# A change to a kernel

A Trainium2 kernel in raw Bass. Each change is traced through the code before it is run; then its result is given, and at the end why.

## The inputs

From the reference program:

~~~python
kernel_name = 'mk_early_fusion_d1_tok_img1024_r4_b38cc3'
~~~

The reference program's inputs, by name, type and shape:

~~~text
x: float32 [64, 3, 64, 64]
txt: float32 [64, 128, 256]
L0_tok_W: float32 [256, 768]
L0_tok_b: float32 [256]
L0_tok_pos_emb: float32 [16, 256]
L0_attn_log_dt: float32 [256, 1]
L0_attn_inv_w_real: float32 [256, 16]
L0_attn_w_imaginary: float32 [256, 16]
L0_attn_B: float32 [256, 16, 2]
L0_attn_P: float32 [1, 256, 16, 2]
L0_attn_C: float32 [256, 16, 2]
L0_attn_D: float32 [256]
L0_ffn_attention_mask: float32 [4, 1, 1024, 1024]
L0_ffn_position_ids: int32 [4, 1024]
L0_ffn_router_w: float32 [256, 1]
L0_ffn_router_b: float32 [1]
L0_ffn_wq: float32 [256, 256]
L0_ffn_wk: float32 [256, 256]
L0_ffn_wv: float32 [256, 256]
L0_ffn_wo: float32 [256, 256]
L0_ffn_w1: float32 [256, 1024]
L0_ffn_w2: float32 [1024, 256]
L0_ffn_ln1: float32 [256]
L0_ffn_ln2: float32 [256]
~~~

## The kernel

This version passes the check below. Parts that the changes do not touch are left out, as marked.

~~~python
from contextlib import ExitStack
import numpy as np
import concourse.bass as bass
from concourse import mybir
F32 = mybir.dt.float32
F16 = mybir.dt.float16
BF16 = mybir.dt.bfloat16
I32 = mybir.dt.int32
U32 = mybir.dt.uint32
ALU = mybir.AluOpType
ACT = mybir.ActivationFunctionType
AX = mybir.AxisListType.X
P = 128
S = 64
TOK = 144
D = 256
POS = TOK // 2
CH = 8
NCH = POS // CH
KC = 768 // P
FR = S // 2 + 1
HG = 8
HF = D // HG
TCH = 16
NT = D // TCH
TRING = 3
UCH = 64
NU = D // UCH
QT = 4
NB = S // QT
GRP = 8
NGRP = D // GRP
CSLOT = 2
SIL = 3
KSEL = int(0.125 * TOK) - 1
SLOT = 32
HD = 16
HP = P // HD
FF = 1024
FC = FF // P
SG = 4
SQ = S // SG
NC = SQ * KSEL
NQ = S // 4
NBB = 4
LN_EPS = 1e-5
RMS_EPS = 1e-6
T_PEAK = 1024.0
X_GAIN = 64.0
NEG = -3.0e38
SKIP_ROW = 30000.0
RW_ACT = 4
PI_LOW = 3.1415925
TWO_PI = (6.28125, 0.0019350051879882812, float(2 * np.pi - 6.28125 - 0.0019350051879882812))
ORDER = [1, 2, 3, 0, 4, 5, 6, 7, 8]
def gemm_plan():
    plan = [("cs", s, i) for s in range(SG) for i in range(2)] + [("u", s, i) for s in range(SG) for i in range(2)]
    plan += [("mask", 0, 0)]
    def project(s):
        return ([("xt", s, i) for i in range(4)] + [(w, s, h) for h in range(2) for w in ("q", "qr", "k", "kr")]
                + [("v", s, i) for i in range(4)])
    def mlp(s):
        return ([("x2t", s, i) for i in range(4)] + [("h", s, i) for i in range(FC)] + [("y", s, i) for i in range(2)]
                + [("yt", s, i) for i in range(4)])
    plan += project(0)
    for s in range(SG):
        if s + 1 < SG:
            plan += project(s + 1)
        if s >= 1:
            plan += mlp(s - 1)
        plan += [("o", s, i) for i in range(4)]
    return plan + mlp(SG - 1)
BY_ACT = ("cs", "xt", "v", "x2t", "h")
def build(nc, a, out):
    with ExitStack() as ctx:
        def sb(name, shape, dt=F32):
            return ctx.enter_context(nc.sbuf_tensor(name, shape, dt))
        def sem(name):
            return ctx.enter_context(nc.semaphore(name))
        ctx.enter_context(nc.allow_non_contiguous_dma(reason="short rows of the kernel and of constants"))
        h1_rows = nc.dram_tensor("h1_rows", [S * TOK, D], F32, kind="Internal").ap()
        h0 = sb("h0", [P, POS, D])
        work = sb("work", [P, 24576])
        wbuf = sb("wbuf", [P, 20 * D])
        wsm = wbuf[:, 0:12 * D].rearrange("p (w c d) -> p w c d", w=6, c=2)
        w2 = wbuf[:, 12 * D:20 * D].rearrange("p (f d) -> p f d", f=FC)
        w1 = sb("w1", [P, 2, FF])
        ident = sb("ident", [P, P])
        st = sb("st", [P, POS, 6])
        vec = sb("vec", [P, 8, POS])
        small = sb("small", [P, 224])
        s4in = sb("s4in", [P, 9, HF])
        s4v = sb("s4v", [P, 14, HF])
        s4c = sb("s4c", [P, 2 * FR + HG])
        dft = sb("dft", [FR, 2 * S + 1])
        drow_full = sb("drow", [P, D + S + P])
        drow = drow_full[0:1]
        rwb = sb("rwb", [P, D])
        w1f = w1[:, :, :].rearrange("p a b -> p (a b)")
        V_S, V_D, V_Q, V_W, V_R, V_B, V_A, V_Z = range(8)
        wf = work[:, :]
        hn = wf[:, 0:18432].bitcast(F16).rearrange("p (c l j d) -> p c l j d", c=NCH, l=2, j=CH)
        hn32 = wf[:, 0:18432].rearrange("p (c j d) -> p c j d", c=NCH, j=CH)
        toep = wf[:, 18432:24576].bitcast(F16).rearrange("p (r t l c) -> p r t l c", r=TRING, t=P, l=2)
        stage = wbuf[:, 0:16 * D].bitcast(F16).rearrange("p (b x c) -> p b x c", b=UCH // TCH, c=TCH)
        img = wf[:, 18432:24576].rearrange("p (k n q) -> p k n q", k=KC, n=CH)
        junk4 = wf[:, 20448:22496].rearrange("p (j d) -> p j d", j=CH)
        wT = wsm[:, 0:3].rearrange("p a b d -> p (a b d)").rearrange("p (k d) -> p k d", k=KC)
        brow = wsm[:, 3, 0]
        posb = w2
        t32_even = w1f.rearrange("p (j d) -> p j d", j=CH)
        def sil(n):
            return w1f[:, (n % SIL) * GRP * POS:(n % SIL + 1) * GRP * POS]
        late = h0[:, 5 * CH:POS].rearrange("p j d -> p (j d)")
        rhsA = late[:, 0:2048].rearrange("p (f c e) -> p f c e", f=HF, c=8)
        rhsB = late[:, 2048:4096].rearrange("p (f c e) -> p f c e", f=HF, c=8)
        NE = HF * FR
# ... lines 118 to 145 left out
        ones_b = wf[0:S, 19968:20032].bitcast(BF16)
        hT = h0[:, 0:9].rearrange("p j d -> p (j d)")[:, 0:FC * NC].rearrange("p (f n) -> p f n", f=FC)
        yT = h0[:, 12:16].rearrange("p j d -> p (j d)").rearrange("p (h t i) -> p h t i", h=2, t=SQ)
        x2T = h0[:, 16:20].rearrange("p j d -> p (j d)").rearrange("p (c n) -> p c n", c=2)
# ... lines 150 to 152 left out
        def col(name, n=1):
            if name not in cols:
                cols[name] = sum(w for _, w in cols.values()), n
            o, w = cols[name]
            assert o + w <= 32
            return small[:, o:o + w]
        eps_ln, eps_rms, amax, kscale, yscale, am64, am1 = (
            col(x) for x in ("eps_ln", "eps_rms", "amax", "kscale", "yscale", "am64", "am1"))
        cst = col("cst", 5)
        own_head = col("own_head", HP)
# ... lines 163 to 174 left out
        ssq = s4v[:, 7, 0:16]
        ssq2 = s4v[:, 7, 16:32]
        rms1 = s4v[:, 9, 0:16]
        rms2 = s4v[:, 8, 0:16]
        rr2 = s4v[:, 8, 16:32]
        posi = small[:, 192:200].bitcast(I32)
        invf = small[:, 200:216]
        base = s4in[0:S].rearrange("p a b -> p (a b)")[:, 0:TOK]
        c_c, c_s, c_e = s4c[:, 0:FR], s4c[:, FR:2 * FR], s4c[:, 2 * FR:]
        psum = ctx.enter_context(nc.psum_tensor("psum", [P, 8, 512], F32))
        names = """const s4in rope img pos khl act_s4 dve x rhs q g k am amt amb emb embv var std nrm t32 hi lo
            tz rwprod rwdot conv built tba tbv sil addv addp wload w1load wready mload var3 std3 rows w72 wmov idx idxp idxr ind seldg oh
            tabf tabs tab tokload rvar rstd g1 ssq rms1 rms1r gemm evv eva qk kx sc pin pexp pt pv ot x1 ssq2 rms2 rms2r
            hrow h2row fin outc outd mbank h1out poolw""".split()
        s = {n: sem("s_" + n) for n in names}
        s_txt = [sem(f"s_txt{c}") for c in range(NCH)]
        s_scat = [sem(f"s_scat{g}") for g in range(SG)]
        s_gath = [sem(f"s_gath{q}") for q in range(NQ)]
        plan = gemm_plan()
        use_of = {u: n for n, u in enumerate(plan)}
        emptied = []
        for n, (what, _, _) in enumerate(plan):
            by = what in BY_ACT
            emptied.append((by, 1 + sum(1 for b, _ in emptied if b == by)))
# ... lines 199 to 203 left out
        def later_builds(n):
            m = 2 * NB + 2 * (n - 4)
            return (m, m + 1) if 2 * NB <= m < NU * NB else ()
        def early_builds(n):
            return range(6 * (n - 3), min(6 * (n - 2), 2 * NB)) if n >= 3 else ()
        def unit_kept(eng, u):
            for by in ("tba", "tbv"):
                count = max([c for b, c in toep_emptied[:(u + 1) * NB] if b == by] + [0])
                if count:
                    eng.wait_ge(s[by], count)
        def placed(eng, n):
            eng.wait_ge(s_toep[n % TRING], 32 * (n // TRING + 1))
        def keep_toep(eng, copy, m):
            u, k = divmod(m, NB)
            if u >= 2 and k < 2:
                for n in range(4 * (u - 2) + 1, 4 * (u - 2) + 4):
                    placed(eng, n)
            eng.wait_ge(s["built"], m + 1)
            h = slice(64 * (u % 2), 64 * (u % 2) + 64)
            copy(stage[h, :, k * 2 * QT:(k + 1) * 2 * QT, :].rearrange("p b x c -> p x b c"),
                 psum[h, 4 + m % 4, :].rearrange("p (x b c) -> p x b c", b=UCH // TCH, c=TCH)).then_inc(s[toep_emptied[m][0]], 1)
        def bank(u):
            return psum[:, 4 + use_of[u] % 4, :]
        def embedded(j):
            b = j // 2 if j < 4 else 2 + j // 2
            return psum[:, b, j % 2 * D:j % 2 * D + D]
        def pos_of(c):
            return slice(c * CH, c * CH + CH)
        def t32(n):
            return t32_even if n % 2 == 0 else hn32[:, ORDER[-1]]
        junk_a = drow_full[:, 0:D]
        junk_v = st[:, :, :].rearrange("p a b -> p (a b)")[:, 0:D]
        def row1(x, n):
            return x.rearrange("p (o d) -> p o d", o=1).to_broadcast([x.shape[0], n, x.shape[1]])
        def col1(x, n):
            return x.rearrange("p (f o) -> p f o", o=1).to_broadcast([x.shape[0], x.shape[1], n])
        def add_group(eng, n):
            x = h0[:, :, n * GRP:(n + 1) * GRP]
            return eng.tensor_tensor(x, x, sil(n).rearrange("p (c j) -> p j c", c=GRP), ALU.add)
        block = ctx.enter_context(nc.Block())
        @block.sync
        def _(sp):
# ... lines 246 to 254 left out
            def text(c):
                for g in range(2):
                    lo = (c - 1) * CH + 64 * g
                    sp.dma_start(h0[64 * g:64 * g + 64, pos_of(c), :], a["txt"][:, lo:lo + CH, :]).then_inc(s_txt[c], 16)
# ... lines 259 to 272 left out
            for n in range(NT):
# ... lines 274 to 278 left out
                for g in range(2):
                    h = slice(64 * (u % 2), 64 * (u % 2) + 64)
                    sp.dma_start(toep[64 * g:64 * g + 64, n % TRING, 64 * g:64 * g + 64],
                                 stage[h, k].rearrange("p (t l) c -> p t l c", l=2)).then_inc(s_toep[n % TRING], 16)
            rows = h1_rows.rearrange("(s t) d -> s t d", t=TOK)
            for half in range(2):
                d = slice(half * D // 2, (half + 1) * D // 2)
                sp.wait_ge(s["addv"], NGRP // 4 * (half + 1))
                sp.wait_ge(s["addp"], NGRP // 4 * (half + 1))
                for g in range(2):
                    h = slice(64 * g, 64 * g + 64)
                    sp.dma_start(rows[:, 8 * g:8 * g + 8, d], h0[h, 0:8, d]).then_inc(s["h1out"], 16)
                    sp.dma_start(rows[:, 16 + 64 * g:80 + 64 * g, d], h0[h, 8:POS, d]).then_inc(s["h1out"], 16)
# ... lines 292 to 310 left out
        def _(pe):
# ... lines 312 to 319 left out
            def embed(j):
                for k in range(KC):
                    ins = mm(embedded(j), img[:, k, j, :], wT[:, k, :], start=(k == 0), stop=(k == KC - 1))
                if j % 2:
                    ins.then_inc(s["emb"], 1)
# ... lines 325 to 339 left out
            def build(m):
                if m >= 4:
                    by, count = toep_emptied[m - 4]
                    pe.wait_ge(s[by], count)
                elif m == 0:
                    pe.wait_ge(s["embv"], CH // 2)
                u, k = divmod(m, NB)
                for i in range(QT):
                    t = k * QT + i
                    ins = mm(psum[64 * (u % 2):64 * (u % 2) + 64, 4 + m % 4, i * 2 * UCH:(i + 1) * 2 * UCH],
                             pick[:, S - 1 - t:2 * S - 1 - t], kp[:, :, u * UCH:(u + 1) * UCH], start=True, stop=True)
                ins.then_inc(s["built"], 1)
# ... lines 352 to 389 left out
            def begin(u):
                n = use_of[u]
                if n >= 4:
                    by, count = emptied[n - 4]
                    pe.wait_ge(s["eva"] if by else s["evv"], count)
                return bank(u)
            pe.wait_ge(s["oh"], 1)
            pe.wait_ge(s["tab"], 1)
            parts = [(bb * KSEL, (bb + 1) * KSEL, bb) for bb in range(NBB - 1)]
            for g in range(SG):
                for i in range(2):
                    o = begin(("cs", g, i))
                    for lo, hi, bb in (parts + [(3 * KSEL, NC, 3)] if g == 0 else [(0, NC, 3)]):
                        c = slice(g * NC + lo, g * NC + hi)
                        mm(o[:, lo:hi], tab[:, 0, bb, i, :], su[:, 0, c], start=True, stop=False)
                        ins = mm(o[:, lo:hi], tab[0:16, 1, bb, i, :], su[0:16, 1, c], start=False, stop=True)
                    ins.then_inc(s["gemm"], 1)
            pe.wait_ge(s["mload"], 32)
            for g in range(SG):
                for i in range(2):
                    o = begin(("u", g, i))
                    rows = P if i == 0 else TOK - P
                    for lo, hi, bb in (parts + [(3 * KSEL, NC, 3)] if g == 0 else [(0, NC, 3)]):
                        c = slice(g * NC + lo, g * NC + hi)
                        mm(o[0:rows, lo:hi], am[:, 0, bb, P * i:P * i + rows], su[:, 0, c], start=True, stop=False)
                        ins = mm(o[0:rows, lo:hi], am[0:16, 1, bb, P * i:P * i + rows], su[0:16, 1, c], start=False, stop=True)
                    ins.then_inc(s["gemm"], 1)
            o = begin(("mask", 0, 0))
            pe.wait_ge(s["mbank"], 1)
            pe.wait_ge(s["evv"], emptied[use_of[("u", SG - 1, 1)]][1])
            for t in range(S):
                c = slice(t * KSEL, (t + 1) * KSEL)
                b, q = t % 4, t // 4
                mm(o[32 * b:32 * b + KSEL, q * KSEL:(q + 1) * KSEL], su[:, 2, c], su[:, 0, c], start=True, stop=False)
                ins = mm(o[32 * b:32 * b + KSEL, q * KSEL:(q + 1) * KSEL], su[0:16, 3, c], su[0:16, 1, c], start=False, stop=True)
            ins.then_inc(s["gemm"], 1)
            def project(g):
                for i in range(4):
                    o = begin(("xt", g, i))
                    pe.wait_ge(s["hrow"], 4 * g + i + 1)
                    for c in range(2):
                        ins = pe.transpose(o[:, c * P:(c + 1) * P], hnr[:, i % 2, c * P:(c + 1) * P], ident[:, :])
                    ins.then_inc(s["gemm"], 1)
                pe.wait_ge(s["eva"], emptied[use_of[("xt", g, 3)]][1])
                if g == 0:
                    pe.wait_ge(s["wready"], 1)
                for h in range(2):
                    for w, name in ((0, "q"), (2, "qr"), (1, "k"), (3, "kr")):
                        o = begin((name, g, h))
                        for c in range(2):
                            x = xT[:, c, :].rearrange("p (t i) -> p t i", i=SLOT)[:, :, 0:KSEL]
                            ins = mm(o[:, 0:NC], wsm[:, w, c, h * P:(h + 1) * P], x, start=(c == 0), stop=(c == 1))
                        ins.then_inc(s["gemm"], 1)
                for i in range(4):
                    o = begin(("v", g, i))
                    for c in range(2):
                        ins = mm(o[:, 0:D], xT[:, c, i * P:(i + 1) * P], wsm[:, 4, c, :], start=(c == 0), stop=(c == 1))
                    ins.then_inc(s["gemm"], 1)
            def scores(g):
                pe.wait_ge(s["qk"], 2 * (g + 1))
                pe.wait_ge(s["kx"], 2 * (g + 1))
                if g >= 1:
                    pe.wait_ge(s["ot"], g)
                for q in range(4):
                    for h in range(2):
                        for b in range(4):
                            t = 4 * q + b
                            ins = mm(psum[32 * b:32 * b + 32, q, h * HP * KSEL:(h + 1) * HP * KSEL], qT[:, h, t, :],
                                     kx[:, h, t].rearrange("p e i -> p (e i)"), start=True, stop=True)
                ins.then_inc(s["sc"], 1)
            def attend(g):
                pe.wait_ge(s["pt"], g + 1)
                pe.wait_ge(s["eva"], emptied[use_of[("v", g, 3)]][1])
                for q in range(4):
                    for h in range(2):
                        for b in range(4):
                            for r in range(4):
                                ins = mm(psum[32 * r:32 * r + 32, b, (2 * q + h) * 34:(2 * q + h) * 34 + 34],
                                         vv[32 * b:32 * b + KSEL, g % 2, q, h * P + 32 * r:h * P + 32 * r + 32],
                                         prT[32 * b:32 * b + KSEL, q, HP * h + 2 * r:HP * h + 2 * r + 2, 0:KSEL], start=True, stop=True)
                ins.then_inc(s["pv"], 1)
            def merge(g):
                pe.wait_ge(s["ot"], g + 1)
                for i in range(4):
                    o = begin(("o", g, i))
                    for h in range(2):
                        ins = mm(o[:, 0:D], oT[:, i, h].rearrange("p b i -> p (b i)"), wsm[:, 5, h, :],
                                 start=(h == 0), stop=(h == 1))
                    ins.then_inc(s["gemm"], 1)
            def mlp(g):
                for i in range(4):
                    o = begin(("x2t", g, i))
                    pe.wait_ge(s["h2row"], 4 * g + i + 1)
                    for c in range(2):
                        ins = pe.transpose(o[:, c * P:(c + 1) * P], hnr2[:, i % 2, c * P:(c + 1) * P], ident[:, :])
                    ins.then_inc(s["gemm"], 1)
                pe.wait_ge(s["eva"], emptied[use_of[("x2t", g, 3)]][1])
                if g == 0:
                    pe.wait_ge(s["wready"], 2)
                for f in range(FC):
                    o = begin(("h", g, f))
                    for c in range(2):
                        x = x2T[:, c, :].rearrange("p (t i) -> p t i", i=SLOT)[:, :, 0:KSEL]
                        ins = mm(o[:, 0:NC], w1[:, c, f * P:(f + 1) * P], x, start=(c == 0), stop=(c == 1))
                    ins.then_inc(s["gemm"], 1)
                for h in range(2):
                    o = begin(("y", g, h))
                    for f in range(FC):
                        if h == 0:
                            pe.wait_ge(s["eva"], emptied[use_of[("h", g, f)]][1])
                        ins = mm(o[:, 0:NC], w2[:, f, h * P:(h + 1) * P], hT[:, f, :], start=(f == 0), stop=(f == FC - 1))
                    ins.then_inc(s["gemm"], 1)
                pe.wait_ge(s["evv"], emptied[use_of[("y", g, 1)]][1])
                for i in range(4):
                    o = begin(("yt", g, i))
                    for h in range(2):
                        ins = pe.transpose(o[:, h * P:(h + 1) * P], yT[:, h, 4 * i:4 * i + 4, :].rearrange("p t i -> p (t i)"),
                                           ident[:, :])
                    ins.then_inc(s["gemm"], 1)
            project(0)
            for g in range(SG):
                scores(g)
                if g + 1 < SG:
                    project(g + 1)
                attend(g)
                if g >= 1:
                    mlp(g - 1)
                merge(g)
            mlp(SG - 1)
        @block.scalar
        def _(act):
            fn = act.activation
            act.wait_ge(s["s4in"], 32)
            fn(s4v[:, 0, :], s4in[:, 0, :], ACT.Exp).then_inc(s["act_s4"], 1)
            fn(s4v[:, 1, :], s4in[:, 1, :], ACT.Exp).then_inc(s["act_s4"], 1)
            for n, c in enumerate(ORDER):
                act.wait_ge(s["var"], n + 1)
                fn(vec[:, V_D, pos_of(c)], vec[:, V_Q, pos_of(c)], ACT.Sqrt, bias=eps_ln, scale=1.0 / D).then_inc(s["std"], 1)
                act.wait_ge(s["nrm"], n + 1)
                if n == NCH - 1:
                    act.wait_ge(s["lo"], n)
                for j in range(CH):
                    q = c * CH + j
                    ins = fn(hn[:, c, 0, j, :], h0[:, q, :], ACT.Identity, bias=vec[:, V_B, q:q + 1], scale=vec[:, V_R, q:q + 1])
                ins.then_inc(s["hi"], 1)
                for m in early_builds(n)[0::2]:
                    keep_toep(act, act.copy, m)
            act.wait_ge(s["tabf"], 1)
            fn(rp[:, 2:4], rp[:, 2:4], ACT.Sin).then_inc(s["tabs"], 1)
            act.wait_ge(s["lo"], NCH)
            for n in range(NGRP):
                act.wait_ge(s["conv"], n + 1)
                if n >= SIL:
                    act.wait_ge(s["addv"] if (n - SIL) % 2 == 0 else s["addp"], (n - SIL) // 2 + 1)
                k = 2 * (n % CSLOT)
                fn(sil(n).rearrange("p (b x) -> p b x", b=2), psum[:, k:k + 2, 0:4 * POS], ACT.Silu, scale=yscale
                   ).then_inc(s["sil"], 1)
                for m in later_builds(n)[0:1]:
                    keep_toep(act, act.copy, m)
            for c in range(RW_ACT):
                act.wait_ge(s["rwprod"], c + 1)
                for q in range(c * CH, (c + 1) * CH):
                    ins = fn(hn32[:, c, q % CH, :], hn32[:, c, q % CH, :], ACT.Identity, accum_out=vec[:, V_W, q:q + 1])
            ins.then_inc(s["rwdot"], 1)
            act.wait_ge(s["var3"], 1)
            fn(vec[:, V_D, :], vec[:, V_Q, :], ACT.Sqrt, bias=eps_ln, scale=1.0 / D).then_inc(s["std3"], 1)
            def routed(g):
                q4 = slice(4 * g, 4 * g + 4)
                act.wait_ge(s["rvar"], g + 1)
                fn(sd[:, q4], sq_[:, q4], ACT.Sqrt, bias=eps_ln, scale=1.0 / D).then_inc(s["rstd"], 1)
                act.wait_ge(s["rows"], g + 1)
                for q in range(4 * g, 4 * g + 4):
                    fn(gs[:, q], h1s[:, q], ACT.Identity, bias=nb[:, q:q + 1], scale=rr[:, q:q + 1]).then_inc(s["g1"], 1)
                    act.wait_ge(s["g1"], q + 1)
                    if q >= 1:
                        act.wait_ge(s["ssq"], q)
                    fn(junk_a, gs[:, q], ACT.Square, accum_out=ssq[:, q:q + 1]).then_inc(s["ssq"], 1)
                act.wait_ge(s["ssq"], 4 * g + 4)
                fn(rms1[:, q4], ssq[:, q4], ACT.Sqrt, bias=eps_rms, scale=1.0 / D).then_inc(s["rms1"], 1)
            def empty(u, dst, src, func=ACT.Copy):
                act.wait_ge(s["gemm"], use_of[u] + 1)
                fn(dst, src, func).then_inc(s["eva"], 1)
            routed(0)
            for g in range(SG):
                for i in range(2):
                    empty(("cs", g, i), cs[:, i, g * NC:(g + 1) * NC], bank(("cs", g, i))[:, 0:NC])
            def project(g):
                act.wait_ge(s["rms1r"], g + 1)
                for i in range(4):
                    q = 4 * g + i
                    if q < 2:
                        act.wait_ge(s["eva"], emptied[use_of[("cs", SG - 1, 1)]][1])
                    else:
                        act.wait_ge(s["gemm"], use_of[("xt", (q - 2) // 4, (q - 2) % 4)] + 1)
                    fn(hnr[:, i % 2], gs[:, q], ACT.Identity, scale=r1[:, q:q + 1]).then_inc(s["hrow"], 1)
                    if i >= 1:
                        turn(g, i - 1)
                turn(g, 3)
                for i in range(4):
                    if g >= 2:
                        act.wait_ge(s["pv"], g - 1)
                    empty(("v", g, i), vv[:, g % 2, i], bank(("v", g, i))[:, 0:D])
            def turn(g, i):
                if g >= 1:
                    act.wait_ge(s["gemm"], use_of[("v", g - 1, 3)] + 1)
                empty(("xt", g, i), xT[:, :, i * P:(i + 1) * P], bank(("xt", g, i))[:, 0:2 * P].rearrange("p (c n) -> p c n", c=2))
            def mlp(g):
                for i in range(4):
                    act.wait_ge(s["ssq2"], 4 * g + i + 1)
                    fn(rms2[:, 4 * g + i:4 * g + i + 1], ssq2[:, 4 * g + i:4 * g + i + 1], ACT.Sqrt, bias=eps_rms,
                       scale=1.0 / D).then_inc(s["rms2"], 1)
                    act.wait_ge(s["rms2r"], 4 * g + i + 1)
                    fn(hnr2[:, i % 2], x1[:, g % 2, i], ACT.Identity, scale=rr2[:, 4 * g + i:4 * g + i + 1]).then_inc(s["h2row"], 1)
                    if g >= 1:
                        act.wait_ge(s["gemm"], use_of[("h", g - 1, FC - 1)] + 1)
                    else:
                        act.wait_ge(s["outd"], 32 * NCH)
                    empty(("x2t", g, i), x2T[:, :, i * P:(i + 1) * P],
                          bank(("x2t", g, i))[:, 0:2 * P].rearrange("p (c n) -> p c n", c=2))
                for f in range(FC):
                    if g >= 1:
                        act.wait_ge(s["gemm"], use_of[("y", g - 1, 1)] + 1)
                    empty(("h", g, f), hT[:, f, :], bank(("h", g, f))[:, 0:NC], ACT.Gelu_apprx_tanh)
            def exps(g):
                act.wait_ge(s["pin"], g + 1)
                p3 = pr.rearrange("p q c i -> p (q c) i")[:, :, 0:KSEL]
                fn(p3, p3, ACT.Exp).then_inc(s["pexp"], 1)
            project(0)
            routed(1)
            for g in range(SG):
                exps(g)
                if g + 1 < SG:
                    project(g + 1)
                if g + 2 < SG:
                    routed(g + 2)
                if g >= 1:
                    mlp(g - 1)
            mlp(SG - 1)
        @block.vector
        def _(v):
            done = [0]
            TT = v.tensor_tensor
            def link(ins):
                done[0] += 1
                ins.then_inc(s["dve"], 1)
                v.wait_ge(s["dve"], done[0])
            def moments(dst_s, dst_d, dst_q, x):
                TT(dst_s, x[:, :, 1], x[:, :, 4], ALU.add)
                TT(dst_q, x[:, :, 2], x[:, :, 5], ALU.add)
                link(TT(dst_d, x[:, :, 1], x[:, :, 4], ALU.subtract))
                link(v.scalar_tensor_tensor(dst_d, dst_d, D / 4.0, dst_d, ALU.mult, ALU.mult))
                return TT(dst_q, dst_q, dst_d, ALU.add)
            v.memset(eps_ln, LN_EPS)
            v.memset(eps_rms, RMS_EPS)
            v.wait_ge(s["s4in"], 32)
            v.wait_ge(s["act_s4"], 2)
            dt, ew, aw, bw = (s4v[:, i, :] for i in range(4))
            TT(aw, ew, dt, ALU.mult)
            link(TT(bw, s4in[:, 2, :], dt, ALU.mult))
            cb, sb_ = row1(c_c, HF), row1(c_s, HF)
            TT(er, col1(aw, FR), cb, ALU.mult)
            link(TT(t1, col1(bw, FR), cb, ALU.mult))
            link(TT(ei, sb_, t1, ALU.subtract))
            TT(iv, ei, ei, ALU.mult)
            link(TT(t1, er, er, ALU.mult))
            link(TT(iv, iv, t1, ALU.add))
            link(v.reciprocal(iv, iv))
            TT(er, er, iv, ALU.mult)
            TT(ei, ei, iv, ALU.mult).then_inc(s["x"], 1)
            v.wait_ge(s["pos"], 48)
            link(TT(posb[:, :, :], posb[:, :, :], row1(brow, 8), ALU.add))
            def kernel_spectrum():
                v.wait_ge(s["q"], 1)
                link(v.tensor_copy(late[0:FR, 0:2048], psum[0:FR, 4:8, :].rearrange("p b x -> p (b x)")))
                v.wait_ge(s["const"], 144)
                q = [qs[:, i] for i in range(8)]
                g = [gt[:, i] for i in range(8)]
                c = dft[:, 2 * S:2 * S + 1]
                TT(g[0], q[1], q[2], ALU.mult)
                TT(g[1], q[5], q[6], ALU.mult)
                TT(g[2], q[1], q[6], ALU.mult)
# ... lines 671 to 679 left out
                link(TT(g[6], g[6], g[7], ALU.add))
                link(v.reciprocal(g[6], g[6]))
                TT(g[1], g[0], g[4], ALU.mult)
                TT(g[3], g[2], g[5], ALU.mult)
# ... lines 684 to 692 left out
            def kernel_parts():
# ... lines 694 to 703 left out
                v.tensor_scalar(yscale, amax, 1.0 / (T_PEAK * X_GAIN), None, ALU.mult).then_inc(s["amb"], 1)
                link(v.reciprocal(kscale, amax))
                link(v.tensor_scalar(kscale, kscale, T_PEAK, None, ALU.mult))
                link(v.tensor_scalar(ksb, ksb, kscale[0:S], None, ALU.mult))
# ... lines 708 to 730 left out
            def normaliser(n):
                p = pos_of(ORDER[n])
                v.wait_ge(s["std"], n + 1)
                link(v.reciprocal(vec[:, V_R, p], vec[:, V_D, p]))
                link(v.tensor_scalar(vec[:, V_R, p], vec[:, V_R, p], X_GAIN, None, ALU.mult))
                v.scalar_tensor_tensor(vec[:, V_B, p], vec[:, V_S, p], -0.5, vec[:, V_R, p], ALU.mult, ALU.mult
                                       ).then_inc(s["nrm"], 1)
            def low_part(n):
                v.wait_ge(s["hi"], n + 1)
                v.wait_ge(s["t32"], n + 1)
                TT(hn[:, ORDER[n], 1], t32(n), hn[:, ORDER[n], 0], ALU.subtract).then_inc(s["lo"], 1)
# ... lines 742 to 785 left out
            def junk_of(q):
                return (hn32[:, q // CH] if q // CH != RW_ACT else junk4)[:, q % CH, :]
            for q in range(RW_ACT * CH, POS):
                v.tensor_tensor_reduce(junk_of(q), h0[:, q, :], rwb[:, :], 1.0, 0.0, ALU.mult, ALU.add,
# ... lines 790 to 792 left out
            v.wait_ge(s["std3"], 1)
            link(v.reciprocal(vec[:, V_R, :], vec[:, V_D, :]))
            link(v.scalar_tensor_tensor(vec[:, V_B, :], vec[:, V_S, :], -0.5, vec[:, V_R, :], ALU.mult, ALU.mult))
            TT(vec[:, V_W, :], vec[:, V_W, :], vec[:, V_R, :], ALU.mult)
# ... lines 797 to 806 left out
            def top24(x, y, z):
                link(v.max(m8[:, 0:8], x))
                link(v.match_replace(y, m8[:, 0:8], x, NEG))
                link(v.max(m8[:, 8:16], y))
                link(v.match_replace(z, m8[:, 8:16], y, NEG))
                link(v.max(m8[:, 16:24], z))
# ... lines 813 to 855 left out
            def begin(u):
                v.wait_ge(s["gemm"], use_of[u] + 1)
                return bank(u)
            v.memset(oT.rearrange("p q h b i -> p (q h b i)"), 0.0)
            link(v.memset(qT.rearrange("p h t i -> p (h t i)"), 0.0))
            def routed(g):
                q4 = slice(4 * g, 4 * g + 4)
                for q in range(4 * g, 4 * g + 4):
                    v.wait_ge(s_gath[q], 16)
                    ins = v.bn_stats(st2[:, q, :], h1s[:, q, :])
                link(ins)
                moments(sm[:, q4], sd[:, q4], sq_[:, q4], st2[:, q4, :]).then_inc(s["rvar"], 1)
                v.wait_ge(s["rstd"], g + 1)
                link(v.reciprocal(rr[:, q4], sd[:, q4]))
                v.scalar_tensor_tensor(nb[:, q4], sm[:, q4], -0.5, rr[:, q4], ALU.mult, ALU.mult).then_inc(s["rows"], 1)
                for q in range(4 * g, 4 * g + 4):
                    v.wait_ge(s["g1"], q + 1)
                    link(v.tensor_tensor_reduce(junk_v, gs[:, q], rwb[:, :], 1.0, 0.0, ALU.mult, ALU.add, wsel[:, q:q + 1]))
                    v.scalar_tensor_tensor(h1s[:, q], gs[:, q], notm[:, q:q + 1], h1s[:, q], ALU.mult, ALU.add)
                v.tensor_scalar(wsel[:, q4], wsel[:, q4], rbias, None, ALU.add)
                v.wait_ge(s["rms1"], g + 1)
                v.reciprocal(r1[:, q4], rms1[:, q4]).then_inc(s["rms1r"], 1)
            routed(0)
            for g in range(SG):
                for i in range(2):
                    o = begin(("u", g, i))
# ... lines 882 to 888 left out
            def project(g):
                c0 = slice(g * NC, (g + 1) * NC)
                if g >= 1:
                    v.wait_ge(s["sc"], g)
                for h in range(2):
                    for w in ("q", "k"):
                        o = begin((w, g, h))
                        if g == 0 and h == 0 and w == "q":
                            v.wait_ge(s["eva"], emptied[use_of[("cs", SG - 1, 1)]][1])
                        TT(tmp[:, 0], o[:, 0:NC], cs[:, 0, c0], ALU.mult).then_inc(s["evv"], 1)
                        o = begin((w + "r", g, h))
                        TT(tmp[:, 1], o[:, 0:NC], cs[:, 1, c0], ALU.mult).then_inc(s["evv"], 1)
                        v.wait_ge(s["evv"], emptied[use_of[(w + "r", g, h)]][1])
                        t3 = [tmp[:, x].rearrange("p (t i) -> p t i", t=SQ) for x in range(2)]
                        if w == "q":
                            link(TT(qT[:, h, :, 0:KSEL], t3[0], t3[1], ALU.add))
                            v.sem_inc(s["qk"], 1)
                        else:
                            link(TT(kT[:, h], t3[0], t3[1], ALU.add))
                if g == 0:
                    v.wait_ge(s["outd"], 32 * NCH)
                for h in range(2):
                    for e in range(HP):
                        ins = v.tensor_scalar(kx[:, h, :, e, :], kT[:, h], own_head[:, e:e + 1], None, ALU.mult)
                    ins.then_inc(s["kx"], 1)
            def softmax(g):
                v.wait_ge(s["sc"], g + 1)
                if g >= 1:
                    v.wait_ge(s["pv"], g)
                p4 = pr.rearrange("p q c i -> p (q c) i")[:, :, 0:KSEL]
                link(TT(pr[:, :, :, 0:KSEL], psum[:, 0:4, 0:2 * HP * KSEL].rearrange("p q (c k) -> p q c k", k=KSEL),
                        msk[:, 4 * g:4 * g + 4, :].rearrange("p q (o k) -> p q o k", o=1).to_broadcast([P, 4, 2 * HP, KSEL]),
                        ALU.add))
                link(v.reduce_max(mx, p4, AX))
                TT(p4, p4, col1(mx, KSEL), ALU.subtract).then_inc(s["pin"], 1)
            def weights(g):
                p4 = pr.rearrange("p q c i -> p (q c) i")[:, :, 0:KSEL]
                v.wait_ge(s["pexp"], g + 1)
                link(v.reduce_sum(rinv, p4, AX))
                link(v.reciprocal(rinv, rinv))
                link(TT(p4, p4, col1(rinv, KSEL), ALU.mult))
                v.transpose(prT.rearrange("p q c i -> p (q c i)"), pr.rearrange("p q c i -> p (q c i)")
                            ).then_inc(s["pt"], 1)
            def heads_out(g):
                v.wait_ge(s["pv"], g + 1)
                if g >= 1:
                    v.wait_ge(s["gemm"], use_of[("o", g - 1, 3)] + 1)
                o8 = oT.rearrange("p q h b i -> p (q h) b i")
                pp = psum[:, 0:4, 0:8 * 34].rearrange("p b (x e i) -> p b x e i", x=8, e=2)
                for b in range(4):
                    ins = v.tensor_scalar(o8[:, :, b, 0:KSEL], pp[:, b, :, 0, :], cst[:, 3:4], None, ALU.mult)
                link(ins)
                for b in range(4):
                    ins = v.scalar_tensor_tensor(o8[:, :, b, 0:KSEL], pp[:, b, :, 1, :], cst[:, 4:5], o8[:, :, b, 0:KSEL],
                                                 ALU.mult, ALU.add)
                ins.then_inc(s["ot"], 1)
            def merge(g):
                for i in range(4):
                    o = begin(("o", g, i))
                    if g >= 2:
                        v.wait_ge(s_scat[g - 2], 64)
                    q = 4 * g + i
                    TT(x1[:, g % 2, i], o[:, 0:D], gs[:, q], ALU.add).then_inc(s["evv"], 1)
                    v.wait_ge(s["evv"], emptied[use_of[("o", g, i)]][1])
                    v.tensor_tensor_reduce(gs[:, q], x1[:, g % 2, i], x1[:, g % 2, i], 1.0, 0.0, ALU.mult, ALU.add,
                                           ssq2[:, q:q + 1]).then_inc(s["ssq2"], 1)
            def rms2_of(g):
                for i in range(4):
                    q = 4 * g + i
                    v.wait_ge(s["rms2"], q + 1)
                    v.reciprocal(rr2[:, q:q + 1], rms2[:, q:q + 1]).then_inc(s["rms2r"], 1)
            def mlp(g):
                rms2_of(g)
                if g == 0:
                    v.wait_ge(s["outd"], 32 * NCH)
                    link(v.memset(yT.rearrange("p h t i -> p (h t i)"), 0.0))
                for h in range(2):
                    o = begin(("y", g, h))
                    if g >= 1:
                        v.wait_ge(s["gemm"], use_of[("yt", g - 1, 3)] + 1)
                    v.tensor_copy(yT[:, h, :, 0:KSEL], o[:, 0:NC].rearrange("p (t i) -> p t i", t=SQ)).then_inc(s["evv"], 1)
                for i in range(4):
                    q = 4 * g + i
                    o = begin(("yt", g, i))
                    x = x1[:, g % 2, i]
                    TT(x, x, o[:, 0:D], ALU.add).then_inc(s["evv"], 1)
                    v.wait_ge(s["evv"], emptied[use_of[("yt", g, i)]][1])
                    v.scalar_tensor_tensor(x, x, wsel[:, q:q + 1], h1s[:, q], ALU.mult, ALU.add).then_inc(s["fin"], 1)
            project(0)
            routed(1)
            for g in range(SG):
                softmax(g)
                weights(g)
                if g + 1 < SG:
                    project(g + 1)
                heads_out(g)
                if g + 2 < SG:
                    routed(g + 2)
                if g >= 1:
                    mlp(g - 1)
                merge(g)
            mlp(SG - 1)
        @block.gpsimd
        def _(pool):
            steps = [0]
            def link(ins):
                steps[0] += 1
                ins.then_inc(s["poolw"], 1)
                pool.wait_ge(s["poolw"], steps[0])
            TT = pool.tensor_tensor
            pool.wait_ge(s["s4in"], 32)
            pool.wait_ge(s["act_s4"], 1)
            dt = s4v[:, 0, :]
            Br, Bi, Pr, Pi, Cr, Ci = (s4in[:, 3 + i, :] for i in range(6))
            ta, tb = s4v[:, 12, :], s4v[:, 13, :]
            for ab, (xr, xi, yr, yi, sg) in enumerate([(Br, Bi, Cr, Ci, 1), (Br, Bi, Pr, Pi, -1),
                                                       (Pr, Pi, Cr, Ci, 1), (Pr, Pi, Pr, Pi, -1)]):
                re, im = s4v[:, 4 + ab, :], s4v[:, 8 + ab, :]
                TT(ta, xr, yr, ALU.mult)
                link(TT(tb, xi, yi, ALU.mult))
                link(TT(re, ta, tb, ALU.subtract if sg > 0 else ALU.add))
                TT(ta, xi, yr, ALU.mult)
                link(TT(tb, xr, yi, ALU.mult))
                link(TT(im, ta, tb, ALU.add if sg > 0 else ALU.subtract))
            link(TT(s4v[:, 4:12, :], s4v[:, 4:12, :], row1(dt, 8), ALU.mult))
            eb = row1(c_e, HF)
            for i in range(4):
                re, im = col1(s4v[:, 4 + i, :], HG), col1(s4v[:, 8 + i, :], HG)
                TT(rhsA[:, :, i, :], re, eb, ALU.mult)
                TT(rhsA[:, :, 4 + i, :], im, eb, ALU.mult)
                ins = TT(rhsB[:, :, i, :], im, eb, ALU.mult)
            link(ins)
            link(pool.tensor_scalar(s4v[:, 4:8, :], s4v[:, 4:8, :], -1.0, None, ALU.mult))
            for i in range(4):
                ins = TT(rhsB[:, :, 4 + i, :], col1(s4v[:, 4 + i, :], HG), eb, ALU.mult)
            ins.then_inc(s["rhs"], 1)
            pool.wait_ge(s["x"], 1)
            for n, c in enumerate(ORDER):
                pool.wait_ge(s["nrm"], n + 1)
                if n >= 2:
                    pool.wait_ge(s["lo"], n - 1)
                for j in range(CH):
                    q = c * CH + j
                    ins = pool.tensor_scalar(t32(n)[:, j, :], h0[:, q, :], vec[:, V_R, q:q + 1], vec[:, V_B, q:q + 1],
                                             ALU.mult, ALU.add)
# ... lines 1034 to 1088 left out
            for q in range(NQ):
                pool.wait_ge(s["fin"], q + 1)
                pool.indirect_dma_start(out.rearrange("s t d -> (s t) d"), bass.IndirectOffsetOnAxis(ap=idxs[:, q:q + 1], axis=0),
                                        x1[:, q // 4 % 2, q % 4, :], None, bounds_check=S * TOK - 1, oob_is_err=False
                                        ).then_inc(s_scat[q // 4], 16)
            for g in range(SG):
                pool.wait_ge(s_scat[g], 64)
def _constants():
# ... lines 1097 to 1120 left out
    out["invf"] = np.broadcast_to(np.concatenate([inv, inv]), (P, HD))
    return {"pick": pick.astype(np.float16)} | {k: np.ascontiguousarray(x, dtype=np.float32) for k, x in out.items()}
def _lay_out(i):
    i = {k: np.asarray(v) for k, v in i.items()}
    h = {}
    def states(x):
        return x.reshape(HF, HG, 16).transpose(2, 1, 0).reshape(P, HF)
    h["s4in"] = np.stack([states(np.broadcast_to(i["L0_attn_log_dt"], (D, 16))), states(i["L0_attn_inv_w_real"]),
                          states(i["L0_attn_w_imaginary"])]
# ... lines 1130 to 1141 left out
    for name, src in (("txt", "txt"), ("b", "L0_tok_b"), ("pos_emb", "L0_tok_pos_emb"), ("rw", "L0_ffn_router_w"),
                      ("rb", "L0_ffn_router_b"), ("wq", "L0_ffn_wq"), ("wk", "L0_ffn_wk"), ("wv", "L0_ffn_wv"),
                      ("wo", "L0_ffn_wo"), ("w1", "L0_ffn_w1"), ("w2", "L0_ffn_w2")):
        h[name] = i[src]
    return {k: np.ascontiguousarray(x) for k, x in h.items()}
def program(nc, arrays):
    args = {n: nc.dram_tensor("in_" + n, x.shape, mybir.dt.from_np(x.dtype), kind="ExternalInput").ap()
            for n, x in arrays.items()}
    out = nc.dram_tensor("out_rows", (S, TOK, D), F32, kind="ExternalOutput").ap()
    build(nc, args, out)
def kernel(**inputs):
    import concourse.bacc as bacc
    from concourse.bass_utils import run_bass_kernel_spmd as run
    arrays = {**_lay_out(inputs), **_constants()}
    nc = bacc.Bacc("TRN2", target_bir_lowering=False, num_devices=1)
    program(nc, arrays)
    r = run(nc, [{"in_" + n: x for n, x in arrays.items()}], core_ids=[0])
    return r.results[0]["out_rows"]
~~~

## The check

Each version is built for the chip and then run in the instruction-level simulator with its race detector on. The run must end, and the outputs must be finite and agree with the reference within bounds. A version can fail by a data race, a semaphore race, a deadlock, NaN or inf, wrong values, a read of memory that it has not written, or a refusal by the build. The simulator fills memory that was never written with NaN and refuses most reads of bytes that still belong to an earlier tile. The race detector takes semaphore waits and drains, with what follows from them, as order. Queue order serves between TensorE's matmuls and transposes, except in the row-tile case below; on another engine it does not order a compute instruction's write after an earlier compute instruction's read, whatever the distance. It also counts as data races, when nothing orders them, two engines on one PSUM bank and 32-partition quadrant, reads included; two matmuls from different row tiles of one tiling mode into one bank and quadrant; and two Pool instructions in which different Q7 cores both read or both write the same 16 partitions, the cores being counted from each operand's start partition. A wait on an engine's compute instruction covers its earlier compute instructions. Most reads of SBUF or PSUM bytes last written under another tensor's name are refused, padding included.

## Change 1, to the kernel above

~~~diff
--- before.py
+++ after.py
@@ -59,17 +59,18 @@
     def project(s):
         return ([("xt", s, i) for i in range(4)] + [(w, s, h) for h in range(2) for w in ("q", "qr", "k", "kr")]
                 + [("v", s, i) for i in range(4)])
-    def mlp(s):
-        return ([("x2t", s, i) for i in range(4)] + [("h", s, i) for i in range(FC)] + [("y", s, i) for i in range(2)]
-                + [("yt", s, i) for i in range(4)])
+    def hidden(s):
+        return [("x2t", s, i) for i in range(4)] + [("h", s, i) for i in range(FC)]
+    def outer(s):
+        return [("y", s, i) for i in range(2)] + [("yt", s, i) for i in range(4)]
     plan += project(0)
     for s in range(SG):
         if s + 1 < SG:
             plan += project(s + 1)
         if s >= 1:
-            plan += mlp(s - 1)
+            plan += hidden(s - 1) + outer(s - 1)
         plan += [("o", s, i) for i in range(4)]
-    return plan + mlp(SG - 1)
+    return plan + hidden(SG - 1) + outer(SG - 1)
 BY_ACT = ("cs", "xt", "v", "x2t", "h")
 def build(nc, a, out):
     with ExitStack() as ctx:
@@ -476,7 +477,7 @@
                         ins = mm(o[:, 0:D], oT[:, i, h].rearrange("p b i -> p (b i)"), wsm[:, 5, h, :],
                                  start=(h == 0), stop=(h == 1))
                     ins.then_inc(s["gemm"], 1)
-            def mlp(g):
+            def hidden(g):
                 for i in range(4):
                     o = begin(("x2t", g, i))
                     pe.wait_ge(s["h2row"], 4 * g + i + 1)
@@ -492,6 +493,7 @@
                         x = x2T[:, c, :].rearrange("p (t i) -> p t i", i=SLOT)[:, :, 0:KSEL]
                         ins = mm(o[:, 0:NC], w1[:, c, f * P:(f + 1) * P], x, start=(c == 0), stop=(c == 1))
                     ins.then_inc(s["gemm"], 1)
+            def outer(g):
                 for h in range(2):
                     o = begin(("y", g, h))
                     for f in range(FC):
@@ -511,11 +513,14 @@
                 scores(g)
                 if g + 1 < SG:
                     project(g + 1)
+                if g >= 1:
+                    hidden(g - 1)
                 attend(g)
                 if g >= 1:
-                    mlp(g - 1)
+                    outer(g - 1)
                 merge(g)
-            mlp(SG - 1)
+            hidden(SG - 1)
+            outer(SG - 1)
         @block.scalar
         def _(act):
             fn = act.activation
@@ -981,9 +986,9 @@
                 weights(g)
                 if g + 1 < SG:
                     project(g + 1)
-                heads_out(g)
                 if g + 2 < SG:
                     routed(g + 2)
+                heads_out(g)
                 if g >= 1:
                     mlp(g - 1)
                 merge(g)
~~~

### Trace

1. Hunks in order.
 - `gemm_plan`: `mlp(s)` is split into `hidden(s)` (x2t, h) and `outer(s)` (y, yt). The plan concatenates them as before, and `use_of` and `emptied` follow from it.
 - TensorE `mlp(g)` is cut into `hidden(g)` and `outer(g)`. This touches banks 4 to 7 and `gemm`, `h2row`, `eva`, `evv`, `wready`.
 - TensorE main loop: `hidden(g - 1)` now stands before `attend(g)`, and `outer(g - 1)` after it. `attend` writes banks 0 to 3 and increments `pv`.
 - VectorE main loop: `routed(g + 2)` moves ahead of `heads_out(g)`. This touches `st2`, `sm`, `rr`, `nb`, `wsel`, `h1s`, `r1`, `junk_v` and semaphores `rvar`, `rows`, `rms1r`.
 - ScalarE and Pool code is unchanged.

2. Does the plan still match TensorE's issue order? The list for s=1 is project(2), x2t(0) x4, h(0) x8, y(0) x2, yt(0) x4, o(1) x4. TensorE at g=1 issues project(2), hidden(0), attend(1), outer(0), merge(1). `attend` takes no `begin`, so it has no plan entry. The order of `gemm` increments equals plan order, and `bank(u)` is unchanged for every unit. ScalarE and VectorE evacuate in the same order per semaphore as before, so every `emptied` count stands. `hidden(0)` keeps its `begin` waits. This place is consistent.

3. Does the split lose a wait? `hidden` ends with the h loop, and `outer` opens with the y loop. The latter still holds `pe.wait_ge(s["eva"], emptied[use_of[("h", g, f)]][1])` for h == 0. The `wready` wait of 2 stays in `hidden` ahead of the first `w1` read, and so ahead of `outer`'s `w2` read on the same queue. No wait is dropped.

4. Does `attend` now collide in PSUM with the units around it? It writes `psum[..., b, ...]` for b 0 to 3, while `bank(u)` is `4 + use_of[u] % 4`. The two sets are disjoint. Banks 0 to 3 were last read by `softmax(g)`, and `attend` waits `pt >= g + 1`, set by `v.transpose` later on that VectorE queue. The `link` after softmax's add waits for the read of banks 0 to 3 to finish, so this order holds.

5. First trip, g=0. TensorE runs scores(0), project(1), attend(0), merge(0), with no hidden. VectorE runs softmax(0), weights(0), project(1), routed(2), heads_out(0), merge(0).
 Can routed(2) stall before heads_out(0)? It waits `s_gath[8..11] >= 16`, `rstd >= 3`, `g1 >= 9..12` and `rms1 >= 3`. ScalarE at g=0 runs exps(0), project(1), routed(2). In project(1) it waits `rms1r >= 2` (VectorE's routed(1), earlier), and its `pv` wait applies only for g >= 2. `turn(1, i)` needs `gemm` through v(0,3), issued in project(0). TensorE's project(1) comes before attend(0) and does not depend on heads_out(0). ScalarE's routed(2) then waits `rvar >= 3` and `rows >= 3`, set within VectorE's routed(2). The gathers' issue lines are left out, so their own waits cannot be checked; nothing printed ties them to `ot` or `pv`. On the printed lines trip 0 proceeds.

6. Could routed(2) on VectorE overwrite something attend(0) is reading, now that no `pv` wait precedes it? attend reads `vv` and `prT`; routed writes `h1s`, `wsel`, `st2`, `junk_v` and the small statistics. `junk_v` is a view of `st`. The placement of `vv`, `prT`, `st2` and `h1s` is in left-out lines, so an overlap cannot be shown and is not assumed. ScalarE's share of routed(2), writing `gs` and `junk_a`, already could run beside attend(0) before the change.

7. merge(0) on VectorE sets `ssq2` to 1..4. TensorE's merge(0) needs `ot >= 1` from heads_out(0), which needs `pv >= 1` from attend(0); none of these wait on hidden at g=0. Trip 0 ends.

8. Middle trip, g=1, on TensorE: scores(1), project(2), then `hidden(0)`. Its first unit x2t(0,0) meets `pe.wait_ge(s["h2row"], 4 * g + i + 1)`, so `h2row >= 1`. `attend(1)` stands behind this wait on the same engine, so `pv` stays at 1 until it passes.

9. Who raises `h2row` to 1? Only ScalarE's `mlp(0)`, through `fn(hnr2[:, i % 2], x1[:, g % 2, i], ...).then_inc(s["h2row"], 1)`. ScalarE at g=1 passes exps(1), project(2) and routed(3), then enters mlp(0). There `ssq2 >= 1` holds from step 7 and `rms2` goes to 1. Next comes `act.wait_ge(s["rms2r"], 4 * g + i + 1)`, that is `rms2r >= 1`.
 The ordering inside project(2) on ScalarE also needs checking: its `v` evacuations wait `pv >= g - 1`, with g=2, so `pv >= 1`, which attend(0) supplied.

10. Who raises `rms2r`? Only VectorE's `rms2_of(g)`, called first in VectorE's `mlp(g)`. VectorE at g=1 runs softmax(1), weights(1), project(2), routed(3), heads_out(1), then mlp(0). `heads_out(1)` opens with `v.wait_ge(s["pv"], g + 1)`, so `pv >= 2`.
 The second `pv` increment comes only from `attend(1)`.

11. Does the cycle close? TensorE in hidden(0) waits `h2row >= 1`; ScalarE in mlp(0) waits `rms2r >= 1`; VectorE in heads_out(1) waits `pv >= 2`; TensorE's attend(1) is queued behind hidden(0). Could a semaphore wait be passed over? The Trainium skill says the tensor engine's queue lets only LDWEIGHTS be pulled ahead while matmuls stay in program order, and here a TensorE-issued wait precedes the transposes. Before the change attend(1) stood ahead of `mlp(0)` on TensorE, so `pv` reached 2 first. The `routed` move on VectorE did not put `rms2_of(0)` ahead of `heads_out(1)`; it moved only `routed`. The cycle holds on every schedule.

12. Remaining places. For g=2 and g=3 the same pattern would recur with `h2row >= 5` and `>= 9`, and the final `hidden(3)`, `outer(3)` after the loop follow all attends, so they would not. No new operand, shape or allocation appears, so the build has nothing new to refuse by rule or by space.

13. Weighing: step 6 leaves an overlap that no printed line shows. Step 11 is a wait cycle among three engines, certain at g=1 and independent of timing. The forecast is that the run stops with TensorE on `h2row`, ScalarE on `rms2r` and VectorE on `pv`.

Verdict before the run: it deadlocks (chance of passing: 2 in 100).

### Result

The version deadlocked.

~~~text
DeadlockException: Deadlock detected!
simulate(): machine quiescent with 10 timeline(s) still parked — deadlock:
  Core 0: PE waits for ACT, ACT waits for DVE, DVE waits for PE.
  Core 0: PE is stuck at I-2054 (Matmult, kernel.py:485): s_h2row (Sem175) is 0 and must be >= 1. ACT I-3427 (Activation, kernel.py:607) would add 1, but ACT is stuck at it; 15 more instructions would add to it.
  Core 0: ACT is stuck at I-3427 (Activation, kernel.py:607): s_rms2r (Sem173) is 0 and must be >= 1. DVE I-4731 (Reciprocal, kernel.py:964) would add 1, but comes 9 instructions after I-4720, where DVE is stuck; 15 more instructions would add to it.
  Core 0: DVE is stuck at I-4720 (EventSemaphore, just before kernel.py:944): s_pv (Sem168) is 1 and must be >= 2. PE I-2223 (Matmult, kernel.py:468) would add 1, but comes 156 instructions after I-2054, where PE is stuck; 2 more instructions would add to it.
  Core 0: PL is stuck at I-5353 (RegisterMove, just before kernel.py:1096): s_fin (Sem176) is 0 and must be >= 1. DVE I-4748 (TensorScalarPtr, kernel.py:981) would add 1, but comes 18 instructions after I-4720, where DVE is stuck; 15 more instructions would add to it.
  Core 0: SP is stuck at I-5431 (EventSemaphore, just after kernel.py:309): barrier_Pool_Activation_PE_DVE_SP_release (Sem97) is 0 and must be >= 1. PL I-5434 (EventSemaphor
~~~

## Trying a fix

Step 11 found it: PE stands on `s_h2row` 0, ACT on `s_rms2r` 0, DVE on `s_pv` 1. PL's `s_fin` wait follows; SP's line is cut. A repair must run `rms2_of(g - 1)` before `heads_out(g)`, yet after `routed(g + 2)`, which ScalarE reaches before its `mlp`.

~~~diff
--- before.py
+++ after.py
@@ -964,5 +964,4 @@
                     v.reciprocal(rr2[:, q:q + 1], rms2[:, q:q + 1]).then_inc(s["rms2r"], 1)
             def mlp(g):
-                rms2_of(g)
                 if g == 0:
                     v.wait_ge(s["outd"], 32 * NCH)
@@ -989,8 +988,11 @@
                 if g + 2 < SG:
                     routed(g + 2)
+                if g >= 1:
+                    rms2_of(g - 1)
                 heads_out(g)
                 if g >= 1:
                     mlp(g - 1)
                 merge(g)
+            rms2_of(SG - 1)
             mlp(SG - 1)
         @block.gpsimd
~~~

`rms2_of(g - 1)` needs only `rms2`, which ScalarE raises after `ssq2` from the previous `merge` and after x2t transposes that do not need `pv` of this trip. ScalarE can then serve all of `hidden(g - 1)`, and `attend(g)` follows. The order of `rms2r` increments and every count stay. The remaining risk is storage sharing in the left-out lines: `x2T` and `hT` are now filled before `attend(g)` has read `prT` and `vv`. That seems unlikely. Chance of passing: 86 in 100.

The patched version passed the check.

The pass confirms that the ring is open with both moves of the change kept; the patched version was not run on a chip. The patch cures the fault and adds no order beyond the need: `attend(g)` already stands behind `hidden(g - 1)`, which needs all four `rms2r` increments. So `heads_out(g)` gives up no overlap. The "must" in the try holds only while `hidden(g - 1)` stays ahead of `attend(g)` on TensorE and the other engines keep their work and order; putting `hidden(g - 1)` back behind `attend(g)` would also open the ring, but would take back that move. The forecast's word "unlikely" on shared storage was a guess at left-out lines; the run reported no conflict there.

## Why change 1 failed

The rule that decides the case is that an engine's semaphore waits hold up all that follows them in its program order; it follows from the code and the message. Before the change, `attend(g)` stood before `mlp(g - 1)` on TensorE and protected these lines.

A chip would hang too (not run): the code's semaphore waits can never be met, and the Trainium skill's page on hangs lists an unsatisfiable set of waits as a cause.

The trace in hindsight. The forecast was right, and steps 8 to 11 decided it. Step 6 has a false statement: ScalarE's share of routed(2) "already could run beside attend(0) before the change". Before the change VectorE ran `heads_out(0)`, with its `pv` >= 1 wait, ahead of `routed(2)`. ScalarE's `act.wait_ge(s["rvar"], g + 1)`, here 3, therefore came after attend(0). The doubt in step 6 rested on left-out buffer placements. The patched version keeps that move and passed. Step 5 rested on unseen gather lines; the patched version passed with the same order there.

To carry over. When a block is moved earlier on one engine's queue, follow each semaphore it waits on through every engine that raises it, and check whether any of those is itself waiting for something now queued behind the moved block.
